# A change to a kernel

A Trainium2 kernel in raw Bass. Each change is traced through the code before it is run; then its result is given, and at the end why.

## The inputs

The reference program's inputs, by name, type and shape:

~~~text
x: float32 [4, 256, 256]
ctx_512: float32 [4, 256, 64]
L0_attn_Wq: float32 [256, 256]
L0_attn_Wk: float32 [256, 64]
L0_attn_Wv: float32 [256, 64]
L0_attn_Wo: float32 [256, 256]
L0_xattn_Wq: float32 [256, 256]
L0_xattn_Wkv_expand: float32 [512, 64]
L0_xattn_Wout: float32 [256, 256]
L0_ffn_gate_w: float32 [8, 256]
L0_ffn_w_gate: float32 [8, 256, 176]
L0_ffn_w_up: float32 [8, 256, 176]
L0_ffn_w_down: float32 [8, 176, 256]
L0_ffn_sw_gate: float32 [256, 176]
L0_ffn_sw_up: float32 [256, 176]
L0_ffn_sw_down: float32 [176, 256]
~~~

## The kernel

This version passes the check below. Parts that the changes do not touch are left out, as marked.

~~~python
from contextlib import ExitStack
import concourse.bass as bass
from concourse import mybir
ALU = mybir.AluOpType
ACT = mybir.ActivationFunctionType
F32 = mybir.dt.float32
BF16 = mybir.dt.bfloat16
F32R = mybir.dt.float32r
I32 = mybir.dt.int32
U32 = mybir.dt.uint32
AX = mybir.AxisListType
P = 128
B, S, E = 4, 256, 256
T = B * S
NT = T // P
KC = E // P
H1, G1, D1 = 32, 8, 8
H2, D2, LAT = 16, 16, 64
HG = 4
NX, F = 8, 176
FT = (NX + 1) * F
FC = (FT + P - 1) // P
FCR = NX * F // P
FL = FT - (FC - 1) * P
DOWN_CUT = FC // 2
PARTS = 3
Q_PART = (0, 1, 2, 0, 1, 0)
K_PART = (0, 0, 0, 1, 1, 2)
STACK = len(Q_PART)
ROWS = P - PARTS
EPS = 1e-5
RSQRT_GUESS = 0x5F3759DF
NEWTON = 3
NBANK = 8
NPLACE = 3
N_WEIGHTS = 6
LAG_Q2 = 13
DOWN_LAG = 2
NHID = DOWN_LAG + 1
MISC = NBANK - 1
VBANK = 6
GROUPS = [(0, b, g) for b in range(B) for g in range(G1)] + [(1, b, g) for b in range(B) for g in range(H2 // HG)]
PER = (G1, H2 // HG)
DH = (D1, D2)
NK = (G1, H2)
NH = (H1, H2)
class Timeline:
    def __init__(self):
        self.pass1, self.pass2 = {}, {}
        self.items = {}
        self.chain = {}
        self.afterwards = {}
        for b in range(1, B):
            s = PER[0] * (b - 1) + 1
            for i, kind in enumerate(("q1", "k1", "v1")):
                self.add(s + i, 1, (kind, b))
            self.slow_split(s + 1, "q1", b)
            self.fast_split(s + 1, "k1", b)
            self.hook(s + 3, "stack_first", b)
        for b in range(B):
            s = PER[0] * b + 5
            self.add(s, 1, ("k2", b))
            self.slow_split(s + 1, "k2", b)
            self.add(s + 1, 1, ("v2", b))
        for i in range(N_WEIGHTS):
            self.hook(PER[0] + 7 + 3 * i, "weights", i)
        ready = {(0, b): 0 for b in range(B)}
        p1 = p2 = -1
        n = 0
        while n < len(GROUPS):
            a, b, _ = GROUPS[n]
            for i in range(PER[a]):
                p1 = max(p1 + 1, ready[a, b])
                self.pass1[p1] = n + i
            self.hook(p1 + 1, "negmax", a, b)
            self.items.setdefault((p1 + 2, 0), []).insert(0, ("neg", a, b))
            self.hook(p1 + 2, "stack_neg", a, b)
            p2 = max(p2, p1 + 3)
            for i in range(PER[a]):
                p2 = p2 + 1
                self.pass2[p2] = n + i
                if i % HG == HG - 1:
                    self.hook(p2 + 1, "put", n + i - HG + 1)
            s = p2 + 1
            i = B * a + b + NPLACE
            if B <= i < 2 * B:
                self.hook(s, "stack_k2", i - B)
            self.hook(s + 1, "fetch", a, b)
            self.late(s + 3, "scale", a, b)
            self.add(s + 5, 0, ("out", a, b))
            self.late(s + 5, "stats", a + 1, b)
            self.hook(s + 6, "newton", a + 1, b)
            self.late(s + 7, "norm", a + 1, b)
            self.add(s + 9, 0, ("turn", a + 1, b))
            self.add(s + 10, 0, ("q2" if a == 0 else "router", b))
            if a == 0:
                self.fast_split(s + 10, "q2", b)
                ready[1, b] = s + LAG_Q2
            else:
                self.late(s + 10, "gates_a", b)
                self.late(s + 11, "gates_b", b)
                self.add(s + 12, 0, ("gates", b))
            n += PER[a]
        self.attn_steps = p2 + 2
        self.moe0 = self.attn_steps
        self.steps = self.moe0 + 2 * FC + DOWN_LAG
    def slow_split(self, s, *piece):
        self.hook(s, "rest", *piece)
        self.hook(s, "middle", *piece)
        self.hook(s + 1, "split", *piece)
        self.hook(s + 1, "store", *piece)
    def fast_split(self, s, *piece):
        self.late(s, "split", *piece)
        self.hook(s + 1, "store", *piece)
    def late(self, s, *what):
        self.afterwards.setdefault(s, []).append(what)
    def hook(self, s, *what):
        self.chain.setdefault(s, []).append(what)
    def add(self, s, slot, what):
        self.items.setdefault((s, slot), []).append(what)
def rsqrt_steps(eng, link, y, v, t, done=None):
    for k in range(NEWTON):
        link(eng.tensor_tensor(t, y, y, ALU.mult))
        link(eng.tensor_tensor(t, t, v, ALU.mult))
        link(eng.tensor_scalar(t, t, -0.5, 1.5, ALU.mult, ALU.add))
        last = eng.tensor_tensor(y, y, t, ALU.mult)
        if done is None or k < NEWTON - 1:
            link(last)
        else:
            last.then_inc(done, 1)
def decoder_kernel(nc, x, w_first, w_small, w_latent, w_up, w_down, w_down_last, out):
    line = Timeline()
    with ExitStack() as stack:
        def sb(name, shape, dt=F32):
            return stack.enter_context(nc.sbuf_tensor(name, shape, dt))
        def sem(name):
            return stack.enter_context(nc.semaphore(name))
        def sems(name, n):
            return [sem(f"{name}{i}") for i in range(n)]
        def scratch(name, shape, dt):
            return nc.dram_tensor(name, shape, dt, kind="Internal").ap()
# ... lines 142 to 144 left out
        ps = stack.enter_context(nc.psum_tensor("ps", [P, NBANK, 512], F32))
        psb = ps[:, :, :].bitcast(BF16)
        res = sb("res", [P, NT, E])
        xnT = sb("xnT", [P, KC, T])
        stats = sb("stats", [P, 4, 2, 6])
        mean_var = sb("mean_var", [P, 4, 2, 2])
        var_eps = sb("var_eps", [P, 4, 2])
        rstd = sb("rstd", [P, 4, 2])
        newton = sb("newton", [P, 4, 2])
        w_small_s = sb("w_small_s", [P, KC, 3 * E + NX])
        wo_s = [w_small_s[:, :, 0:E], w_small_s[:, :, 2 * E:3 * E]]
# ... lines 156 to 159 left out
        NQKV = E + 2 * G1 * D1
# ... lines 161 to 174 left out
        with nc.sbuf_tensor("q_stack", [P, H1, NPLACE, S], BF16) as q_stack:
            pass
        with ExitStack() as later_use:
            def sb_later(name, shape):
                return later_use.enter_context(nc.sbuf_tensor(name, shape, F32R))
# ... lines 180 to 185 left out
        NPB = 2
# ... lines 187 to 196 left out
        xn_first = probs[:, :, :, :].rearrange("p a b c -> p (a b c)")[:, 0:B * 2 * E]\
            .rearrange("p (b h e) -> p b h e", b=B, h=2)
        xn = sb("xn", [P, 2, E])
        NRAW = 2 * HG
        o_raw = sb("o_raw", [P, NRAW, S])
# ... lines 202 to 229 left out
        s_xn = sem("xn_done")
        s_mm = sem("item_in_psum")
        s_item = sem("item_copied_out")
        s_split = [sem("split_by_vector"), sem("split_by_pool")]
        s_rest = sem("rest_of_piece")
        s_middle = sem("middle_of_piece")
        s_stats = sem("variance_and_guess")
        s_rstd = sem("rstd_done")
        s_parts_out = sems("parts_stored", NPB)
        s_qst = [sems("q0_stacked", B), sems("q1_stacked", B)]
# ... lines 240 to 270 left out
        s_hidhi = sem("hidden_first_halves")
        s_y = sem("result_done")
        s_out = sem("result_stored")
        seq_v = sem("vector_sequence")
        seq_p = sem("pool_sequence")
        def linker(eng, s):
            count = [0]
            def link(ins, n=1):
                count[0] += n
                ins.then_inc(s, n)
                eng.wait_ge(s, count[0])
                return ins
            return link
        first = [("turn", 0, 0), ("q1", 0), ("k1", 0), ("v1", 0)] + [("turn", 0, b) for b in range(1, B)]
        later = []
        for s in range(line.steps):
            later += line.items.get((s, 0), []) + line.items.get((s, 1), [])
        number_of = {it: k for k, it in enumerate(first + later)}
        def by_pool(piece):
            return piece[0] == "k2" or (piece[0] == "q1" and piece[1] > 0)
        pieces = [it for it in first + later if it[0] in ("q1", "k1", "q2", "k2")]
        piece_of = {p: i for i, p in enumerate(pieces)}
        splitter = [1 if by_pool(p) else 0 for p in pieces]
        split_no = [splitter[:i + 1].count(splitter[i]) for i in range(len(pieces))]
        n_stores = {"q1": KC, "q2": KC, "k1": PARTS, "k2": PARTS * KC}
        def stores_until(i):
            return sum(n_stores[pieces[k][0]] for k in range(i % NPB, i + 1, NPB))
        def chains(kind):
            found = [w[1:] for s in range(line.steps) for w in line.chain.get(s, []) + line.afterwards.get(s, [])
                     if w[0] == kind]
            return {w: i for i, w in enumerate(found)}
        order = {k: chains(k) for k in ("negmax", "scale", "gates_a", "gates_b")}
        norm_of = {(0, b): b for b in range(B)} | {w: B + i for w, i in chains("norm").items()}
        NORM_ORDER = {k: ab for ab, k in norm_of.items()}
        last_group = {GROUPS[n][:2]: n for n in range(len(GROUPS))}
        def head_slots(n):
            a, _, g = GROUPS[n]
            return slice(g, H1, G1) if a == 0 else slice(HG * g, HG * g + HG)
        def place_of(a, b):
            return (B * a + b) % NPLACE
        def x_views(hf):
            tok = slice(512 * hf, 512 * hf + 512)
            return x_half[0][:, :, tok], x_half[1][:, :, tok], xnT[:, :, tok]
        def up_views(n):
            fc = n % FC
            m = FL if fc == FC - 1 else P
            return *(u[:, n % 2, :, :, 0:m] for u in up_half), up_s[:, :, :, P * fc:P * fc + m]
        def down_views(n):
            fc = n % FC
            r = FL if fc == FC - 1 else P
            return *(d[0:r, n % 2, :] for d in down_half), down[0:r, fc, :]
        def hid_views(n):
            r = FL if n % FC == FC - 1 else P
            return *(h[0:r, n % NHID, :] for h in hid_half), hidden[0:r, n % 2, :]
        def splits_x(c):
            return {-1: 0, FC - 1: 1}.get(c)
        block = stack.enter_context(nc.Block())
        @block.sync
        def _(sp):
            def load_x(b):
                sp.dma_start(res[:, 2 * b:2 * b + 2, :], x[b].rearrange("(h p) e -> p h e", p=P)).then_inc(s_x[b], 16)
            load_x(0)
            sp.dma_start(wqkv[:, :, :], w_first).then_inc(s_wqkv, 16)
# ... lines 334 to 337 left out
            def store_ones(k):
                sp.wait_ge(s_onesrow, 1)
                sp.wait_ge(s_kzero, k + 1)
                sp.dma_start(k_stack[ROWS:P, G1 * k:G1 * k + G1, :, :].rearrange("p h c t -> p (h c) t"),
                             ones[:, None, :].to_broadcast([PARTS, G1 * NPLACE, S])).then_inc(s_ones[k], 16)
            store_ones(0)
            def store_parts(piece):
                kind, b = piece
                i = piece_of[piece]
                a = 0 if kind in ("q1", "k1") else 1
                dram = (q_dram if kind[0] == "q" else k_dram)[a]
                rows = min(P, dram.shape[1])
                buf = i % NPB
# ... lines 351 to 361 left out
            def stored(piece):
                i = piece_of[piece]
                sp.wait_ge(s_parts_out[i % NPB], 16 * stores_until(i))
            def place_free(a, b):
                i = B * a + b - NPLACE
                if i >= 0:
                    sp.wait_ge(s_p2, 2 * last_group[i // B, i % B] + 2)
            def load_q(a, b):
                d = DH[a]
                tok = slice(b * S, b * S + S)
                r = 0
                for n in range(PARTS, 0, -1):
                    sp.dma_start(q_stack[r:r + n * d, 0:NH[a], place_of(a, b), :],
                                 q_dram[a][0:n, :, tok].rearrange("j (d h) t -> (j d) h t", d=d))\
                      .then_inc(s_qst[a][b], 16)
                    r += n * d
            def load_k(a, b):
                d = DH[a]
                sp.dma_start(k_stack[0:STACK * d, 0:NK[a], place_of(a, b), :],
                             k_dram[a][:, :, b * S:b * S + S].rearrange("j (d h) t -> (j d) h t", d=d))\
                  .then_inc(s_kst[a][b], 16)
            def stack_first(b):
                stored(("q1", b))
                place_free(0, b)
                sp.wait_ge(s_qzero, min(b + 1, NPLACE))
                load_q(0, b)
                stored(("k1", b))
                sp.wait_ge(s_kzero, 1)
                load_k(0, b)
# ... lines 391 to 394 left out
            for s in range(line.steps):
                for what, *arg in line.chain.get(s, []):
                    if what == "store":
                        store_parts(tuple(arg))
                        if arg[0] == "q2":
                            b = arg[1]
                            stored(("q2", b))
                            place_free(1, b)
                            load_q(1, b)
                    if what == "weights":
                        i, = arg
                        if i < 2 * KC:
                            w, c = divmod(i, KC)
                            sp.dma_start(up_s[:, w, c, :], w_up[:, w, c, :]).then_inc(s_moe, 16)
                        elif i < 2 * KC + 1:
                            sp.dma_start(down[:, 0:DOWN_CUT, :], w_down[:, 0:DOWN_CUT, :]).then_inc(s_moe, 16)
                            sp.wait_ge(s_const, 1)
                            for p in range(1, PARTS):
                                sp.dma_start(select[NX * p:NX * p + NX, :], select[0:NX, :]).then_inc(s_sel, 16)
                        else:
                            sp.dma_start(down[:, DOWN_CUT:FC - 1, :], w_down[:, DOWN_CUT:FC - 1, :])\
                              .then_inc(s_moe, 16)
                            sp.dma_start(down[0:FL, FC - 1, :], w_down_last).then_inc(s_moe, 16)
                    if what == "stack_first":
                        stack_first(*arg)
                    if what == "stack_k2":
                        b, = arg
                        stored(("k2", b))
                        place_free(1, b)
                        load_k(1, b)
                    if what == "put":
                        n0, = arg
                        a, b, g0 = GROUPS[n0]
                        d = DH[a]
# ... lines 429 to 434 left out
                    if what == "stack_neg":
                        a, b = arg
                        i = order["negmax"][a, b]
                        sp.wait_ge(s_item, number_of["neg", a, b] + 1)
                        for p in range(PARTS):
                            sp.dma_start(q_stack[ROWS + p:ROWS + p + 1, 0:NH[a], place_of(a, b), :],
                                         neg_T[0:NH[a], i % 2, p, :]).then_inc(s_nst[a][b], 16)
                    if what == "fetch":
                        a, b = arg
                        i = order["scale"][a, b]
                        d = DH[a]
                        for n0 in range(last_group[a, b] + 1 - PER[a], last_group[a, b], HG):
                            sp.wait_ge(s_put[n0 // HG], 16 * HG)
                        if i >= 1:
                            sp.wait_ge(s_scaled, i)
                            sp.wait_ge(s_mm, number_of["out", (i - 1) // B, (i - 1) % B] + 1)
                        sp.dma_start(r_T[:, :], o_dram[a][b, d:d + 1].to_broadcast([d // KC, NH[a], S]))\
                          .then_inc(s_rT, 16)
                        sp.dma_start(o_T[:, :, :], o_dram[a][b, 0:d].rearrange("(c d) h t -> (d h) c t", c=KC))\
                          .then_inc(s_oT, 16)
                if s - line.moe0 in (FC + DOWN_LAG - 1, 2 * FC + DOWN_LAG - 1):
                    hf = (s - line.moe0) // FC - 1
                    for k in range(2):
                        sp.wait_ge(s_y, 2 * hf + k + 1)
                        sp.dma_start(out[2 * hf + k].rearrange("(h p) e -> p h e", p=P),
                                     res[:, 4 * hf + 2 * k:4 * hf + 2 * k + 2, :]).then_inc(s_out, 16)
            sp.wait_ge(s_out, 16 * B)
        def piece_views(piece):
            i = piece_of[piece]
            rows, chunks = (G1 * D1, 1) if piece[0] == "k1" else (P, KC)
            return exact[0:rows, i % NPB, 0:chunks, :], *(parts[0:rows, i % NPB, j, 0:chunks, :]
                                                          for j in range(PARTS))
        def split(eng, link, piece):
            r, hi, mid_, lo = piece_views(piece)
            eng.wait_ge(s_item, number_of[piece] + 1)
            link(eng.tensor_tensor(r, r, hi, ALU.subtract))
            link(eng.tensor_copy(mid_, r))
            eng.tensor_tensor(lo, r, mid_, ALU.subtract).then_inc(s_split[0], 1)
        @block.gpsimd
        def _(pool):
# ... lines 475 to 499 left out
            for s in range(line.steps):
# ... lines 501 to 505 left out
                        pool.affine_select(out=blk, in_=blk, compare_op=ALU.is_ge, fill=0.0, base=0,
                                           pattern=[[0, HG], [1, P]], channel_multiplier=-1).then_inc(s_keep, 1)
                c = s - line.moe0
                if -1 <= c < 2 * FC - 1:
                    hi, lo, w = up_views(c + 1)
                    pool.wait_ge(s_uphi, c + 2)
                    if c >= 1:
                        pool.wait_ge(s_u, c)
                    pool.tensor_tensor(lo, w, hi, ALU.subtract).then_inc(s_uplo, 1)
                if 1 <= c <= 2 * FC:
                    hi, lo, w = down_views(c - 1)
                    pool.wait_ge(s_dnhi, c)
                    if c >= 3:
                        pool.wait_ge(s_down, c - 2)
                    pool.tensor_tensor(lo, w, hi, ALU.subtract).then_inc(s_dnlo, 1)
                for what, *arg in line.chain.get(s, []):
                    piece = tuple(arg)
                    if what == "rest":
                        r, hi, _, _ = piece_views(piece)
                        pool.wait_ge(s_item, number_of[piece] + 1)
                        pool.tensor_tensor(r, r, hi, ALU.subtract).then_inc(s_rest, 1)
                    if what == "split" and by_pool(piece):
                        r, _, mid_, lo = piece_views(piece)
                        pool.wait_ge(s_middle, split_no[piece_of[piece]])
                        pool.tensor_tensor(lo, r, mid_, ALU.subtract).then_inc(s_split[1], 1)
                    if what == "newton":
                        k = norm_of[piece]
                        pool.wait_ge(s_stats, k - B + 1)
                        v, y, t = (z[:, k % 4, :] for z in (var_eps, rstd, newton))
                        rsqrt_steps(pool, link, y, v, t, s_rstd)
        @block.scalar
        def _(act):
            def copy(dst, src, scale=None):
                return act.activation(dst, src, ACT.Copy, scale=scale) if scale else act.copy(dst, src)
            def copy_item(it):
                if it[0] == "out":
                    return
                k = number_of[it]
                bank = k % NBANK if k < len(first) else MISC
                act.wait_ge(s_mm, k + 1)
                kind = it[0]
                if kind == "turn":
                    b = it[2]
                    last = copy(xnT[:, :, b * S:b * S + S], ps[:, bank, :].rearrange("p (c t) -> p c t", c=KC))
                elif kind in ("q1", "q2", "k1", "k2"):
                    i = piece_of[it]
                    buf = i % NPB
                    rows, chunks = (G1 * D1, 1) if kind == "k1" else (P, KC)
                    scale = {"q1": D1 ** -0.5, "q2": D2 ** -0.5}.get(kind)
                    if i >= NPB:
                        j = i - NPB
                        act.wait_ge(s_split[splitter[j]], split_no[j])
                        act.wait_ge(s_parts_out[buf], 16 * stores_until(j))
                    src = ps[0:rows, bank, 0:chunks * S].rearrange("p (c t) -> p c t", c=chunks)
                    copy(exact[0:rows, buf, 0:chunks, :], src, scale)
                    last = copy(parts[0:rows, buf, 0, 0:chunks, :], src, scale)
                elif kind == "v1":
                    b = it[1]
                    act.wait_ge(s_vones, 1)
                    last = copy(v_head[0][:, 2 * b:2 * b + 2, :, 0:D1],
                                ps[:, bank, 0:2 * G1 * D1].rearrange("p (t g d) -> p t g d", t=2, d=D1))
                elif kind == "v2":
                    b = it[1]
                    act.wait_ge(s_vones, 2)
                    last = copy(v_head[1][:, 2 * b:2 * b + 2, :, 0:D2],
                                ps[:, bank, :].rearrange("p (t h d) -> p t h d", t=2, d=D2))
                elif kind == "neg":
                    a, b = it[1:]
# ... lines 574 to 577 left out
                    last = copy(neg_T[0:NH[a], i % 2, :, :],
                                psb[0:NH[a], bank, 0:PARTS * S].rearrange("p (j t) -> p j t", j=PARTS))
                elif kind == "router":
                    last = copy(logits[:, :, :], ps[:, bank, 0:2 * NX].rearrange("p (t e) -> p t e", t=2))
                else:
                    b = it[1]
                    last = copy(gates_T[:, b * S:b * S + S], psb[0:PARTS * NX, bank, 0:S])
                last.then_inc(s_item, 1)
            for it in first:
                copy_item(it)
            for s in range(line.steps):
                for it in line.items.get((s, 0), []):
                    copy_item(it)
                n = line.pass2.get(s)
                if n is not None:
                    act.wait_ge(s_p2, 2 * n + 1)
                    if n >= 2:
                        act.wait_ge(s_pv, n - 1)
                    act.activation(probs[:, n % 2, 0, :], ps[:, 3, :], ACT.Exp).then_inc(s_exp, 1)
                for it in line.items.get((s, 1), []):
                    copy_item(it)
                if n is not None:
                    act.wait_ge(s_p2, 2 * n + 2)
                    act.activation(probs[:, n % 2, 1:3, :], ps[:, 4:6, :], ACT.Exp).then_inc(s_exp, 1)
                before = line.pass2.get(s - 1)
                if before is not None:
                    act.wait_ge(s_pv, before + 1)
                    if before >= NRAW:
                        act.wait_ge(s_put[(before - NRAW) // HG], 16 * HG)
                    copy(o_raw[:, before % NRAW, :], ps[:, VBANK, 0:S]).then_inc(s_raw, 1)
                c = s - line.moe0
                if 0 <= c < 2 * FC:
                    rows = FL if c % FC == FC - 1 else P
                    act.wait_ge(s_g, c + 1)
                    if c >= 2:
                        act.wait_ge(s_hid, c - 1)
                    act.activation(silu[0:rows, c % 2, :], ps[0:rows, c % 2, :], ACT.Silu).then_inc(s_silu, 1)
                if splits_x(c) is not None:
                    hf = splits_x(c)
                    act.wait_ge(s_p2, 2 * len(GROUPS))
                    act.wait_ge(s_item, number_of["turn", 2, 2 * hf + 1] + 1)
                    hi, _, x_ = x_views(hf)
                    copy(hi, x_).then_inc(s_xhi, 1)
# ... lines 621 to 634 left out
                if 0 <= c < 2 * FC:
# ... lines 636 to 640 left out
                    copy(hi, h_).then_inc(s_hidhi, 1)
                for what, *arg in line.chain.get(s, []):
                    if what == "middle":
                        piece = tuple(arg)
                        r, _, mid_, _ = piece_views(piece)
                        act.wait_ge(s_rest, split_no[piece_of[piece]])
                        copy(mid_, r).then_inc(s_middle, 1)
                for what, *arg in line.afterwards.get(s, []):
                    if what == "gates_a":
                        act.wait_ge(s_ga, order["gates_a"][tuple(arg)] + 1)
                        act.activation(expd[:, :, :], shifted[:, :, :], ACT.Exp).then_inc(s_gexp, 1)
        @block.vector
        def _(dve):
            link = linker(dve, seq_v)
            def variance(k, b):
                for h in range(2):
                    last = dve.bn_stats(stats[:, k % 4, h, :], res[:, 2 * b + h, :])
                link(last)
                for h in range(2):
                    last = dve.bn_aggr(mean_var[:, k % 4, h, :], stats[:, k % 4, h, :])
                link(last)
                link(dve.tensor_scalar(var_eps[:, k % 4, :], mean_var[:, k % 4, :, 1], EPS, None, ALU.add))
            def guess(v, y):
                link(dve.tensor_scalar(y.bitcast(I32), v.bitcast(I32), 1, None, ALU.arith_shift_right))
                return dve.tensor_scalar(y.bitcast(I32), y.bitcast(I32), -1, RSQRT_GUESS, ALU.mult, ALU.add)
            def rsqrt(k0, k1):
                v, y, t = (z[:, k0:k1, :] for z in (var_eps, rstd, newton))
                link(guess(v, y))
                rsqrt_steps(dve, link, y, v, t)
            def normed(k, b, dst):
                for h in range(2):
                    last = dve.tensor_scalar(dst[:, h, :], res[:, 2 * b + h, :], mean_var[:, k % 4, h, 0:1],
                                             rstd[:, k % 4, h:h + 1], ALU.subtract, ALU.mult)
                last.then_inc(s_xn, 1)
            def gates(b):
                i = order["gates_b"][b,]
                total, inv, den, rden = (small[:, k, :] for k in range(4))
                dve.wait_ge(s_gexp, i + 1)
                link(dve.tensor_reduce(total, expd[:, :, :], AX.X, ALU.add))
                link(dve.reciprocal(inv, total))
                link(dve.tensor_tensor(prob[:, :, :], expd[:, :, :], inv[:, :, None].to_broadcast([P, 2, NX]),
                                       ALU.mult))
                for h in range(2):
                    link(dve.max(top[:, h, :], prob[:, h, :]))
                for h in range(2):
                    link(dve.max_index(top_at[:, h, :], top[:, h, :], prob[:, h, :]))
                link(dve.tensor_copy(top_f[:, :, :], top_at[:, :, 0:2]))
                link(dve.tensor_tensor(den, top[:, :, 0], top[:, :, 1], ALU.add))
                link(dve.reciprocal(rden, den))
                link(dve.tensor_tensor(top_w[:, :, :], top[:, :, 0:2], rden[:, :, None].to_broadcast([P, 2, 2]),
                                       ALU.mult))
                for h in range(2):
                    for k, gate in enumerate((gate0, gate1)):
                        link(dve.tensor_scalar(gate[:, h, :], number[:, :], top_f[:, h, k:k + 1],
                                               top_w[:, h, k:k + 1], ALU.is_equal, ALU.mult))
                link(dve.tensor_tensor(gate0[:, :, :], gate0[:, :, :], gate1[:, :, :], ALU.add))
                hi, mi, lo = (gate_parts[:, :, j, :] for j in range(PARTS))
                link(dve.tensor_copy(hi, gate0[:, :, :]))
                link(dve.tensor_tensor(gate1[:, :, :], gate0[:, :, :], hi, ALU.subtract))
                link(dve.tensor_copy(mi, gate1[:, :, :]))
                dve.tensor_tensor(lo, gate1[:, :, :], mi, ALU.subtract).then_inc(s_gp, 1)
            dve.wait_ge(s_x[0], 16)
            variance(0, 0)
            rsqrt(0, 1)
            normed(0, 0, xn_first[:, 0])
            for b in range(1, B):
                dve.wait_ge(s_x[b], 16)
                variance(b, b)
            rsqrt(1, B)
            normed(1, 1, xn_first[:, 1])
            split(dve, link, ("q1", 0))
            split(dve, link, ("k1", 0))
            for b in range(2, B):
                normed(b, b, xn_first[:, b])
            for s in range(line.steps):
                for what, *arg in line.chain.get(s, []):
                    if what == "negmax":
                        a, b = arg
                        i = order["negmax"][a, b]
                        w = 2 * NH[a]
                        m, r = rowmax[:, i % 2, 0:w], neg_rest[:, i % 2, 0:w]
                        hi, mi, lo = (neg_parts[:, i % 2, j, 0:w] for j in range(PARTS))
                        dve.wait_ge(s_max, 2 * last_group[a, b] + 2)
                        link(dve.tensor_scalar(m, m, -1.0, None, ALU.mult))
                        link(dve.tensor_copy(hi, m))
                        link(dve.tensor_tensor(r, m, hi, ALU.subtract))
                        link(dve.tensor_copy(mi, r))
                        dve.tensor_tensor(lo, r, mi, ALU.subtract).then_inc(s_neg, 1)
                n = line.pass1.get(s)
                if n is not None:
                    a, b, g = GROUPS[n]
                    i = order["negmax"][a, b]
                    m = rowmax[:, i % 2, :]
                    hs = head_slots(n)
                    dve.wait_ge(s_p1, 2 * n + 1)
                    dve.tensor_reduce(m[:, 0:NH[a]][:, hs], ps[:, 0, :].rearrange("p (h k) -> p h k", h=HG),
                                      AX.X, ALU.max).then_inc(s_max, 1)
                    dve.wait_ge(s_p1, 2 * n + 2)
                    dve.tensor_reduce(m[:, NH[a]:2 * NH[a]][:, hs],
                                      ps[:, 1:3, :].rearrange("p u (h k) -> p h u k", h=HG),
                                      AX.XY, ALU.max).then_inc(s_max, 1)
                for what, *arg in line.afterwards.get(s, []):
                    if what == "scale":
                        a, b = arg
                        i = order["scale"][a, b]
                        dve.wait_ge(s_rT, 16 * (i + 1))
                        link(dve.reciprocal(r_T[:, :], r_T[:, :]))
                        dve.wait_ge(s_oT, 16 * (i + 1))
                        dve.tensor_tensor(o_T[:, :, :], o_T[:, :, :], r_T[:, None, :].to_broadcast([P, KC, S]),
                                          ALU.mult).then_inc(s_scaled, 1)
                    if what == "split":
                        split(dve, link, tuple(arg))
                    if what == "stats":
                        a, b = arg
                        k = norm_of[a, b]
                        i = number_of["out", a - 1, b]
                        dve.wait_ge(s_mm, i + 1)
                        tiles = res[:, 2 * b:2 * b + 2, :]
                        dve.tensor_tensor(tiles, tiles, ps[:, MISC, :].rearrange("p (h e) -> p h e", h=2), ALU.add)\
                           .then_inc(s_item, 1)
                        dve.wait_ge(s_item, i + 1)
                        variance(k, b)
                        guess(var_eps[:, k % 4, :], rstd[:, k % 4, :]).then_inc(s_stats, 1)
                    if what == "norm":
                        a, b = arg
                        k = norm_of[a, b]
                        dve.wait_ge(s_rstd, k - B + 1)
                        if k > B:
                            dve.wait_ge(s_mm, number_of[("turn",) + NORM_ORDER[k - 1]] + 1)
                        normed(k, b, xn)
                    if what == "gates_a":
                        b, = arg
                        dve.wait_ge(s_item, number_of["router", b] + 1)
                        link(dve.tensor_reduce(small[:, 0, :], logits[:, :, :], AX.X, ALU.max))
                        dve.tensor_tensor(shifted[:, :, :], logits[:, :, :],
                                          small[:, 0, :, None].to_broadcast([P, 2, NX]), ALU.subtract)\
                            .then_inc(s_ga, 1)
                    if what == "gates_b":
                        gates(*arg)
                c = s - line.moe0
                if splits_x(c) is not None:
                    hi, lo, x_ = x_views(splits_x(c))
                    dve.wait_ge(s_xhi, splits_x(c) + 1)
                    dve.tensor_tensor(lo, x_, hi, ALU.subtract).then_inc(s_xlo, 1)
                if 0 <= c < 2 * FC:
                    fc = c % FC
                    rows = FL if fc == FC - 1 else P
                    hi, lo, h_ = hid_views(c)
                    dve.wait_ge(s_silu, c + 1)
                    dve.wait_ge(s_u, c + 1)
                    if c >= 1:
                        dve.wait_ge(s_hid, c)
                    if c >= 2:
                        dve.wait_ge(s_hidhi, c - 1)
                        dve.wait_ge(s_h, c - 1)
                    if fc < FCR:
                        link(dve.tensor_tensor(mid[:, :], silu[:, c % 2, :], ps[:, 2 + c % 2, :], ALU.mult))
                        dve.wait_ge(s_e, FCR * (c // FC) + fc + 1)
                        dve.tensor_tensor(h_, mid[:, :], ps[:, 4, :], ALU.mult).then_inc(s_hid, 1)
                    else:
                        dve.tensor_tensor(h_, silu[0:rows, c % 2, :], ps[0:rows, 2 + c % 2, :], ALU.mult)\
                           .then_inc(s_hid, 1)
                    dve.wait_ge(s_hidhi, c + 1)
# ... lines 804 to 806 left out
                if c in (FC + DOWN_LAG - 1, 2 * FC + DOWN_LAG - 1):
                    hf = c // FC - 1
                    dve.wait_ge(s_down, FC * (hf + 1))
                    for k in range(2):
                        tiles = res[:, 4 * hf + 2 * k:4 * hf + 2 * k + 2, :]
                        dve.tensor_tensor(tiles, ps[:, 5 + k, :].rearrange("p (t e) -> p t e", t=2), tiles,
                                          ALU.add).then_inc(s_y, 1)
        @block.tensor
        def _(pe):
            def mm(dst, lhsT, rhs, start=True, stop=True):
                return pe.matmul(dst, lhsT, rhs, start=start, stop=stop)
            def three_passes(dst, pairs, start=True, stop=True, **more):
                todo = [(a[i], b[j]) for a, b in pairs for i, j in ((0, 0), (0, 1), (1, 0))]
                for k, (a, b) in enumerate(todo):
                    last = pe.matmul(dst, a, b, start=start and k == 0, stop=stop and k == len(todo) - 1, **more)
                return last
            def item(it):
                k = number_of[it]
                bank = k % NBANK if k < len(first) else MISC
                if k >= len(first):
                    pe.wait_ge(s_item, k)
                elif k >= NBANK:
                    pe.wait_ge(s_item, k - NBANK + 1)
                kind = it[0]
                dst = ps[:, bank, :]
                if kind == "turn":
                    _, a, b = it
                    src = xn_first[:, b] if a == 0 else xn
                    pe.wait_ge(s_xn, norm_of[a, b] + 1)
                    for h in range(2):
                        for c in range(KC):
                            last = pe.transpose(dst[:, S * c + P * h:S * c + P * h + P], src[:, h, P * c:P * c + P],
                                                ident[:, :])
                elif kind in ("q1", "q2", "k1"):
                    b = it[1]
                    pe.wait_ge(s_item, number_of["turn", 1 if kind == "q2" else 0, b] + 1)
                    w, m, c0 = {"q1": (wqkv, P, 0), "k1": (wqkv, G1 * D1, E), "q2": (wq2, P, 0)}[kind]
                    for n in range(1 if kind == "k1" else KC):
                        for c in range(KC):
                            last = mm(dst[0:m, S * n:S * n + S], w[:, c, c0 + m * n:c0 + m * n + m],
# ... lines 847 to 873 left out
                elif kind == "out":
                    _, a, b = it
                    pe.wait_ge(s_scaled, order["scale"][a, b] + 1)
                    for h in range(2):
                        for c in range(KC):
                            last = mm(dst[:, E * h:E * h + E], o_T[:, c, P * h:P * h + P], wo_s[a][:, c, :],
                                      c == 0, c == KC - 1)
                elif kind == "router":
                    b = it[1]
                    pe.wait_ge(s_item, number_of["turn", 2, b] + 1)
                    for h in range(2):
                        t = 2 * b + h
                        for c in range(KC):
                            last = mm(dst[:, NX * h:NX * h + NX], xnT[:, c, P * t:P * t + P], gate_T[:, c, :],
                                      c == 0, c == KC - 1)
                else:
                    b = it[1]
                    pe.wait_ge(s_gp, order["gates_b"][b,] + 1)
                    for h in range(2):
                        last = pe.transpose(psb[0:PARTS * NX, bank, P * h:P * h + P],
                                            gate_parts[:, h, :, :].rearrange("p j e -> p (j e)"), identb[:, :])
                last.then_inc(s_mm, 1)
            def scores_max(n, blocks):
                a, b, g = GROUPS[n]
# ... lines 898 to 900 left out
                for bank, qb, kb in blocks:
                    if qb == kb:
                        mm(ps[:, bank, :], identb[:, :], mask[:, None, :].to_broadcast([P, HG, P]), True, False)
                    for j, h in enumerate(heads):
                        last = mm(ps[:, bank, P * j:P * j + P],
# ... lines 906 to 938 left out
            for it in first:
                item(it)
            pe.wait_ge(s_item, len(first))
            pe.wait_ge(s_mask, 1)
            pe.wait_ge(s_ones[0], 16)
            pe.wait_ge(s_latent, 16)
            pe.wait_ge(s_small, 16)
            for s in range(line.steps):
# ... lines 947 to 983 left out
                if 0 <= c < 2 * FC:
                    hf, fc = divmod(c, FC)
                    m = FL if fc == FC - 1 else P
                    if fc == 0:
                        pe.wait_ge(s_item, number_of["gates", 2 * hf + 1] + 1)
                        pe.wait_ge(s_xlo, hf + 1)
                    xs = x_views(hf)
# ... lines 991 to 1017 left out
def by_dim(w, heads):
    return w.reshape(w.shape[0], heads, -1).transpose(0, 2, 1).reshape(w.shape[0], -1)
def rows_on_partitions(w):
    return w.reshape(-1, P, w.shape[1]).transpose(1, 0, 2)
def kernel(x, ctx_512, L0_attn_Wq, L0_attn_Wk, L0_attn_Wv, L0_attn_Wo, L0_xattn_Wq, L0_xattn_Wkv_expand,
# ... lines 1023 to 1051 left out
    for name, a in arrays.items():
        given[f"in_{name}"] = a = np.ascontiguousarray(a)
        args.append(nc.dram_tensor(f"in_{name}", a.shape, mybir.dt.from_np(a.dtype), kind="ExternalInput").ap())
    args.append(nc.dram_tensor("out", (B, S, E), F32, kind="ExternalOutput").ap())
# ... lines 1056 to 1059 left out
~~~

## The check

Each version is built for the chip and then run in the instruction-level simulator with its race detector on. The run must end, and the outputs must be finite and agree with the reference within bounds. A version can fail by a data race, a semaphore race, a deadlock, NaN or inf, wrong values, a read of memory that it has not written, or a refusal by the build. The simulator fills memory that was never written with NaN and refuses most reads of bytes that still belong to an earlier tile.

## Change 1, to the kernel above

~~~diff
--- before.py
+++ after.py
@@ -34,7 +34,8 @@
 NBANK = 8
 NPLACE = 3
 N_WEIGHTS = 6
-LAG_Q2 = 13
+URGENT = [(0, B - 2), (0, B - 1), (1, 0), (1, 1)]
+LATER = {(1, B - 2): 3, (1, B - 1): 2}
 DOWN_LAG = 2
 NHID = DOWN_LAG + 1
 MISC = NBANK - 1
@@ -85,21 +86,32 @@
             i = B * a + b + NPLACE
             if B <= i < 2 * B:
                 self.hook(s, "stack_k2", i - B)
-            self.hook(s + 1, "fetch", a, b)
-            self.late(s + 3, "scale", a, b)
-            self.add(s + 5, 0, ("out", a, b))
-            self.late(s + 5, "stats", a + 1, b)
-            self.hook(s + 6, "newton", a + 1, b)
-            self.late(s + 7, "norm", a + 1, b)
-            self.add(s + 9, 0, ("turn", a + 1, b))
-            self.add(s + 10, 0, ("q2" if a == 0 else "router", b))
+            if (a, b) in URGENT:
+                self.hook(s, "fetch", a, b)
+                self.late(s + 2, "scale", a, b)
+                self.add(s + 3, 1, ("out", a, b))
+                self.hook(s + 4, "whole_norm", a + 1, b)
+                self.add(s + 5, 0, ("turn", a + 1, b))
+                s += 5
+            else:
+                s += LATER.get((a, b), 0)
+                self.hook(s + 1, "fetch", a, b)
+                self.late(s + 3, "scale", a, b)
+                self.add(s + 5, 0, ("out", a, b))
+                self.late(s + 5, "stats", a + 1, b)
+                self.hook(s + 6, "newton", a + 1, b)
+                self.late(s + 7, "norm", a + 1, b)
+                self.add(s + 9, 0, ("turn", a + 1, b))
+                s += 10
             if a == 0:
-                self.fast_split(s + 10, "q2", b)
-                ready[1, b] = s + LAG_Q2
+                self.add(s, 1, ("q2", b))
+                self.fast_split(s, "q2", b)
+                ready[1, b] = s + 3
             else:
-                self.late(s + 10, "gates_a", b)
-                self.late(s + 11, "gates_b", b)
-                self.add(s + 12, 0, ("gates", b))
+                self.add(s, 1, ("router", b))
+                self.late(s, "gates_a", b)
+                self.late(s + 1, "gates_b", b)
+                self.add(s + 2, 0, ("gates", b))
             n += PER[a]
         self.attn_steps = p2 + 2
         self.moe0 = self.attn_steps
@@ -295,12 +307,13 @@
         n_stores = {"q1": KC, "q2": KC, "k1": PARTS, "k2": PARTS * KC}
         def stores_until(i):
             return sum(n_stores[pieces[k][0]] for k in range(i % NPB, i + 1, NPB))
-        def chains(kind):
+        def chains(*kinds):
             found = [w[1:] for s in range(line.steps) for w in line.chain.get(s, []) + line.afterwards.get(s, [])
-                     if w[0] == kind]
+                     if w[0] in kinds]
             return {w: i for i, w in enumerate(found)}
         order = {k: chains(k) for k in ("negmax", "scale", "gates_a", "gates_b")}
-        norm_of = {(0, b): b for b in range(B)} | {w: B + i for w, i in chains("norm").items()}
+        norm_of = {(0, b): b for b in range(B)} | {w: B + i for w, i in chains("norm", "whole_norm").items()}
+        newton_of = chains("newton")
         NORM_ORDER = {k: ab for ab, k in norm_of.items()}
         last_group = {GROUPS[n][:2]: n for n in range(len(GROUPS))}
         def head_slots(n):
@@ -530,7 +543,7 @@
                         pool.tensor_tensor(lo, r, mid_, ALU.subtract).then_inc(s_split[1], 1)
                     if what == "newton":
                         k = norm_of[piece]
-                        pool.wait_ge(s_stats, k - B + 1)
+                        pool.wait_ge(s_stats, newton_of[piece] + 1)
                         v, y, t = (z[:, k % 4, :] for z in (var_eps, rstd, newton))
                         rsqrt_steps(pool, link, y, v, t, s_rstd)
         @block.scalar
@@ -699,6 +712,19 @@
                 link(dve.tensor_tensor(gate1[:, :, :], gate0[:, :, :], hi, ALU.subtract))
                 link(dve.tensor_copy(mi, gate1[:, :, :]))
                 dve.tensor_tensor(lo, gate1[:, :, :], mi, ALU.subtract).then_inc(s_gp, 1)
+            def residual(a, b):
+                i = number_of["out", a - 1, b]
+                dve.wait_ge(s_mm, i + 1)
+                tiles = res[:, 2 * b:2 * b + 2, :]
+                dve.tensor_tensor(tiles, tiles, ps[:, MISC, :].rearrange("p (h e) -> p h e", h=2), ALU.add)\
+                   .then_inc(s_item, 1)
+                dve.wait_ge(s_item, i + 1)
+                variance(norm_of[a, b], b)
+            def norm_rows(a, b):
+                k = norm_of[a, b]
+                if k > B:
+                    dve.wait_ge(s_mm, number_of[("turn",) + NORM_ORDER[k - 1]] + 1)
+                normed(k, b, xn)
             dve.wait_ge(s_x[0], 16)
             variance(0, 0)
             rsqrt(0, 1)
@@ -726,6 +752,11 @@
                         link(dve.tensor_tensor(r, m, hi, ALU.subtract))
                         link(dve.tensor_copy(mi, r))
                         dve.tensor_tensor(lo, r, mi, ALU.subtract).then_inc(s_neg, 1)
+                    if what == "whole_norm":
+                        residual(*arg)
+                        k = norm_of[tuple(arg)]
+                        rsqrt(k % 4, k % 4 + 1)
+                        norm_rows(*arg)
                 n = line.pass1.get(s)
                 if n is not None:
                     a, b, g = GROUPS[n]
@@ -751,23 +782,12 @@
                     if what == "split":
                         split(dve, link, tuple(arg))
                     if what == "stats":
-                        a, b = arg
-                        k = norm_of[a, b]
-                        i = number_of["out", a - 1, b]
-                        dve.wait_ge(s_mm, i + 1)
-                        tiles = res[:, 2 * b:2 * b + 2, :]
-                        dve.tensor_tensor(tiles, tiles, ps[:, MISC, :].rearrange("p (h e) -> p h e", h=2), ALU.add)\
-                           .then_inc(s_item, 1)
-                        dve.wait_ge(s_item, i + 1)
-                        variance(k, b)
+                        residual(*arg)
+                        k = norm_of[tuple(arg)]
                         guess(var_eps[:, k % 4, :], rstd[:, k % 4, :]).then_inc(s_stats, 1)
                     if what == "norm":
-                        a, b = arg
-                        k = norm_of[a, b]
-                        dve.wait_ge(s_rstd, k - B + 1)
-                        if k > B:
-                            dve.wait_ge(s_mm, number_of[("turn",) + NORM_ORDER[k - 1]] + 1)
-                        normed(k, b, xn)
+                        dve.wait_ge(s_rstd, newton_of[tuple(arg)] + 1)
+                        norm_rows(*arg)
                     if what == "gates_a":
                         b, = arg
                         dve.wait_ge(s_item, number_of["router", b] + 1)
~~~

### Trace

1. The hunks in order.
 - Constants: `LAG_Q2` goes; `URGENT` holds (0,2), (0,3), (1,0), (1,1); `LATER` is {(1,2): 3, (1,3): 2}.
 - Timeline: urgent groups get fetch at s, scale s+2, out s+3 slot 1, `whole_norm` s+4 (chain), turn s+5 slot 0. All q2/router items move to slot 1.
 - `chains(*kinds)`: `norm_of` numbers norm and whole_norm together; `newton_of` numbers newton alone.
 - Pool: the wait on `s_stats` uses `newton_of`.
 - Vector: `residual`, `norm_rows` and a `whole_norm` branch; stats and norm call the helpers; the `s_rstd` wait uses `newton_of`.

2. Pass-2 schedule. PER = (8, 4), GROUPS ordered (0,0)…(0,3), (1,0)…(1,3). For (0,0): pass 1 at 0..7, negmax hook 8, neg at 9, p2 = max(-1, 10) then incremented, so pass 2 at 11..18. s = p2+1 = 19.
 (0,1): pass 1 at 8..15, p2 = max(18,18), pass 2 at 19..26, s = 27. (0,2): 27..34, s = 35. (0,3): pass 1 24..31, pass 2 35..42, s = 43.

3. Layer-0 events.
 (0,0), not urgent, s=19: fetch 20, scale 22, out 24 slot 0, stats 24, newton 25, norm 26, turn 28, then s=29: q2 at 29 slot 1, split 29, store 30, ready 32.
 (0,1), s=27: fetch 28, scale 30, out 32, stats 32, newton 33, norm 34, turn 36, q2 37, ready 40.
 (0,2), urgent, s=35: fetch 35, scale 37, out 38 slot 1, whole_norm 39, turn 40, q2 40 slot 1, ready 43.
 (0,3), s=43: fetch 43, scale 45, out 46, whole_norm 47, turn 48, q2 48, ready 51.

4. Layer-1 events. (1,0): pass 1 p1 = max(32, 32): 32..35, neg 37, p2 = max(42, 38), pass 2 43..46, s=47. Urgent: fetch 47, scale 49, out 50, whole_norm 51, turn 52, router 52, gates_a 52, gates_b 53, gates 54.
 (1,1): pass 1 max(36,40): 40..43, pass 2 47..50, s=51: fetch 51, scale 53, out 54 slot 1, whole_norm 55, turn 56, router 56, gates 58.
 (1,2): pass 1 44..47, p2 = max(50,50), pass 2 51..54, s=55, then +3 = 58: fetch 59, scale 61, out 63, stats 63, newton 64, norm 65, turn 67, router 68, gates 70.
 (1,3): pass 1 p1 = max(48, 51) = 51..54, p2 = max(54,57) = 57, pass 2 58..61, s=62+2=64: fetch 65, scale 67, out 69, stats 69, newton 70, norm 71, turn 73, router 74, gates_a 74, gates_b 75, gates 76. attn_steps = 63, moe0 = 63.

5. FT = 9·176 = 1584, FC = 13. MoE c = s-63; second half begins c=13, s=76. Is the MoE start consistent with the gates it needs? At fc=0 of half 0 the tensor engine waits for gates (1, b=1), step 58: earlier than 63. Half 1 waits gates b=3, whose item is at 76 slot 0. The body printed at c=13 is step 76; the item loop lies in left-out lines 947 to 983, yet slot 0 items come first on the scalar engine. In the old code gates for (1,3) fell at s+12 = about 74 plus; so it is the new margin that needs testing. `splits_x(c)`: c=12 maps to half 1, s=75, waiting on turn (2,3), issued at 73 on tensor and copied at 73 on scalar. Closed: 73 < 75.

6. Item order, which gives `number_of` and the `s_item` chain. The steps in order: q2 0 (29), out 0,1 (32), turn (36), q2 1 (37), out 0,2 (38), turn 40, q2 2 40, out 0,3 46, turn 48, q2 3 48, out 1,0 50, turn 52, router 52, out 1,1 54, turn 56, router 56. Then gates 54 slot 0 precedes out (1,1) at 54 slot 1. gates 58, out 63, turn 67, router 68, out 69, gates 70, turn 73, router 74, gates 76. Others interleave: k2 at s=8b+5 (5,13,21,29) slot 1 and v2 a step later; q1..v1 for b=1..3 at 1..3, 9..11, 17..19; negs at 9,17,25,33, 37, 45, 49, 56. The scalar copies in the same order, and out is incremented by the vector engine.

7. Is an increment of `s_item` from the vector engine ordered against scalar's? `pe.wait_ge(s_item, k)` before each later item makes one item in flight at a time, and scalar waits `s_mm >= k+1`, so item k's copy is strictly after k-1's increment. `dve.wait_ge(s_item, i+1)` in `residual` follows its own increment. Closed by `pe.wait_ge(s_item, k)`.

8. Does the vector engine reach `whole_norm` without a cycle? Step 39: chain runs there, and no pass 1 falls in step 39. (0,2) out at 38 slot 1 on tensor needs `s_scaled` 3 from step 37 late: earlier on vector. Item k needs all earlier items: q2 1 at 37, copied by scalar at 37 slot 1, whose exact buffer waits on prior splits. Between 38 and 39 no item intervenes: k2 at 29, v2 30, neg (1,0) at 37. Turn (1,2) at step 40 waits on `s_xn`, incremented in step 39's chain.

9. Could the chain order at step 39 or 47 put whole_norm against a negmax? At 55: negmax (1,2) was hooked at p1+1 = 48; (1,3) at 55. So step 55 has negmax (1,3) and whole_norm (1,1). Hook order: whole_norm (1,1) was appended first (n earlier). negmax waits `s_max`, from pass 1 at 54 on the same engine. No item waits inside the negmax. neg (1,3) at 56 slot 0 is `insert(0)`, ahead of turn (2,1) at 56; tensor needs `s_neg` from step 55. Closed.
 The negmax for (1,1) is hooked at 44, for (1,0) at 36.

10. Vector work at step 46: does pass 1 of step 46 wait on tensor, which in turn waits on vector at a later step? Tensor at 46 slot 1 runs out (0,3), needing scaled 4 at vector step 45. Tensor pass 1 for step 47 sits after out at 46. Step 47 vector waits out (s_mm), issued at tensor 46. Fine.

11. k2 and v2 on bank MISC. k2 split: slow_split at s+1. q2 at 29 slot 1 and k2 (3) at 29 slot 1: `add` appends; k2 items are added first in the constructor, then q2. So the order at 29 is k2(3), q2(0). In the old code q2 sat in slot 0, ahead of k2(3). The pieces list therefore becomes … k2(3), q2(0), whereas formerly q2(0), k2(3). The scalar copy of q2(0) at 29 uses buffer i%2 and waits on piece i-2; that is the piece before k2(3).

12. Piece order: q1 0, k1 0, q1 1 (1), k1 1 (2), k2 0 (5), q1 2 (9), k1 2 (10), k2 1 (13), q1 3 (17), k1 3 (18), k2 2 (21), k2 3 (29), q2 0 (29), q2 1 (37), q2 2 (40), q2 3 (48). Indices 0..15. q2 0 is i=12, j=10 = k2 2 (step 21, split by 22, stored at 22): done. Vector's split of q2(0) is late at 29, and pool's of k2(3) at chain 30. Sync at 30 has hooks rest, middle (30), then split/store of k2 3 at 31 (slow_split is called with s+1=30; store at 31). Store of q2 0 is at 30.

13. So sync stores q2(0), piece 12, at 30 and k2(3), piece 11, at 31: inverted but in different buffers, 0 and 1. `s_parts_out` is per buffer, `stores_until` sums per buffer, so buffer order is 10 then 12, and 11 then 13. Does `split_no` hold? Splitters differ: k2 by pool, q2 by vector. But vector's `split` always increments `s_split[0]` and pool's `s_split[1]`; each in piece order. What of `s_rest`, used by pool pieces only: order q1 1, k2 0, …, matching hooks. Closed.

14. Buffer chain for q2 1 (i=13, j=11): waits k2 3's pool split and its stores at 31; q2 1 is copied at 37. q2 2 (i=14, step 40) waits q2 0's stores at 30; q2 3 (i=15, 48) waits q2 1's at 38. Closed.

15. Scalar's middle hook for k2 3 at step 30 needs pool rest at 30, needing `s_item` of k2 3, already copied at 29. No cycle.

16. `place_free` on sync. Place of (1,b) = (4+b)%3: predecessors i-3 = 1+b. load_q(1,0) at step 31 of `store` (hook 30) waits `s_p2` for (0,1), whose pass 2 ends at 26. load_q(1,1) at 38 waits (0,2), ending 34. load_q(1,2) at 41 waits (0,3) ending at 42! Step 41's store of q2 2 thus holds sync until tensor finishes step 42's pass 2.

17. Does anything sync must do at steps 41..42 come before tensor's step 42 can end? Sync's chain at 41 and 42: put for (0,3) groups: hooks at p2+1 with i%4=3: at 39 and 43. stack_neg: (1,0) at p1+2 = 37, done; (1,1) at 45. Scalar at step 42 waits `s_put[(before-8)//4]` for n=30 and earlier: before=30, group 22's put, hooked by 35/39 (group n=20..23 put at 35). Weights hooks at 15,18,…,30. Tensor at 42 runs pass 1 of (1,1), whose load_q was at 38 and load_k hook: stack_k2 for i=B*a+b+3, (0,1) gives i=4 → b=0 at s=27; (0,2) → b=1 at 35; (0,3) → b=2 at 43; (1,0) → b=3 at 47. stack_k2 b=1 was at 35. No cycle.

18. load_q(1,3), hook 49, waits (1,0), whose pass 2 ends at 46. Free. stack_k2 for b=3 at 47 waits `place_free(1,3)`, (1,0), ended 46.

19. Fetch at s, put at the same step. Puts hooked at p2+1 = s for the last half group; they are appended to the chain in the loop before `fetch`, so sync issues put then fetch. Fetch waits `s_put[n0//HG]` for both; put waits (left out) on `s_raw`, written by scalar at step s, after pass 2 of s. Sync then sits until scalar has done `before` at step s. Scalar at step 43 first does the Exp of step 43's pass 2, which relies on tensor. Does tensor's step 43 rely on sync at 43 after the put? stack_k2(2) at 43 is hooked after the puts and before fetch; used at pass 1 of (1,2), step 44. Closed.

20. Fetch also waits `s_scaled >= i` and `s_mm >= number_of["out", prev]+1`. i from `order["scale"]`: late lists by step: (0,0) 22, (0,1) 30, (0,2) 37, (0,3) 45, (1,0) 49, (1,1) 53, (1,2) 61, (1,3) 67: order 0..7, so `(i-1)//B` is right. For fetch (1,0) at 47: waits out(0,3) on tensor at 46. For (1,1) at 51: out (1,0) at tensor 50. (0,2) at 35: out (0,1) at 32. (1,2) at 59: out (1,1) at 54. All behind. `r_T` is overwritten only after scaled; closed.

21. Sync at 35 waits for scalar step 35's raw copy; are there sync jobs at 35 that tensor step 35 needs? stack_neg (1,0) is at 37. neg (0,3) at 33, stacked 33. Fine. At 47: neg(1,1): pass 1 ends 43, negmax 44, neg 45, stacked 45. (1,2): p1=47, negmax 48, stack 49. Fine. Fetch 51: put (1,1) also at 51; load_q(1,3) at 49. Fine.

22. `norm_of` order: chains walks chain + afterwards by step. norm (1,0) 26, norm (1,1) 34, whole (1,2) 39, whole (1,3) 47, (2,0) 51, (2,1) 55, norm (2,2) 65, (2,3) 71: k = 4..11. The slots k%4 run 0..3 twice. `newton_of`: (1,0) 25, (1,1) 33, (2,2) 64, (2,3) 70 → 0..3; s_stats from 24, 32, 63, 69 in that order; s_rstd likewise. Is s_rstd incremented by pool only? `rsqrt` in vector passes no `done`; closed.

23. `variance(k,b)` writes `stats[:, k%4]`. For k=10 (slot 2), step 63: previous use k=6, whole_norm on vector. `newton` slot 2 last written by vector at k=6, pool at 64 writes it after `s_stats`, incremented by vector after the linked rsqrt. Ordered. For k=8 (slot 0), vector's rsqrt at 51 writes `newton[:,0]`, written by pool at 25: s_rstd waited at 26 by vector. k=9 slot 1: pool 33, waited 34. In pool, is the last op's `done` after t's reads? The final tensor_tensor reads t and increments; closed.

24. `rsqrt(k%4, k%4+1)` views `z[:, k0:k1, :]`, [P,1,2]; `variance` links before. Last link in `rsqrt_steps` waits for y before `normed`. mean_var written under link(last) after two bn_aggr: the wait on the second covers the earlier one of the same FIFO engine too; it is an old shape. `normed` reads `res` after `residual`'s wait on i+1.

25. `norm_rows` waits turn of NORM_ORDER[k-1] via s_mm, so `xn` is free: k=6 waits turn (1,1) at 36. k=10 waits turn (2,1) at 56. Old waits kept; `xn_first` lies in probs, unused by k≥4.

26. `xnT` reuse: turn (2,b) overwrites xnT tokens read by q2(b). Scalar waits s_mm of a later item; tensor order covers that. turn (1,b) overwrites what q1/k1/v1 read and does k2/v2 read something else (left out lines 847–873)? Turn (1,b) order vs v2(b): turn (1,3) at 48, v2 3 at 30: earlier anyhow, and turn (1,0) at 28 is unchanged.

27. MISC bank 7 with MoE. Down banks 5, 6; the hidden gate bank 4; others 0..3. Bank 7 stays MISC. Moe starts 63 = p2+2; the last Exp of banks 3..6 is at 61 and VBANK raw at 62. Down matmuls write banks 5 and 6 at c≥2. Pool, MoE: Newton at 64, 70 in chain after up/down splits. The tensor engine during c needs pool's splits of c; pool's chain newton at 64 waits s_stats from vector at 63 "afterwards", before vector's c work. Good: vector at 63 late waits s_mm out (1,2), tensor 63 slot 0. Sync fetch 59/65 no dependency on moe.

28. Is `res` read at the output, half 0, with (2,0),(2,1) only: s_y at c=14, s=77. Half 0 residual tiles were updated at 51, 55. Half 1 stats at 63, 69.

29. x half 0 split at c=-1, s=62: waits turn (2,1) at 56. But `x_half` and the MoE aliases lie over later_use (lines 180–185 left out), overlaying q_stack. Scalar waits `s_p2 >= 2*len(GROUPS)`; the pool and up-split guards sit partly unseen, but their first step, c=-1, remains moe0-1. In old code moe0 = attn_steps similarly. Do o_T, r_T, xn alias? They are allocated separately as far as printed.

30. Half 1's router for (1,3) at 74: vector late gates_a at 74 waits s_item router; scalar copies it at 74 slot 1, before scalar's c=11 work and independent of vector 74's. Scalar slot 1 precedes silu. Tensor's slot 1 position lies in unseen lines; if it follows the step's MoE matmuls, those need vector only from earlier c's. Slot 1 in MoE steps is first used now: if tensor ran slot 1 only inside a pass-2 branch, the run could stall; but scalar's slot 1 loop is outside `if n is not None`. Earlier code had slot 1 items at steps 1..6 with no pass 2, so the tensor loop must serve them there.

31. The gates_a at 74, Exp in scalar "afterwards" at 74, gates_b at 75 vector, waiting s_gexp: ordered. At 52/53 and 56/57 likewise; `expd`, `small` reuse: vector serial, and `shifted` rewritten after s_gexp wait. gates_parts rewritten at 57 while gates item (0) transposed at 54: is there a wait? `gates` writes `hi` at 57 with no s_mm wait, but vector's router wait `s_item >= number_of router(1)+1` (step 56) follows gates 0 at 54 in item order. For (2): router at 68, gates at 70; between comes out (1,3) at 69, gates_b(2) at 69. For (3): router 74 follows gates(2) at 70. For (2) versus gates(1) at 58: router 68 is later. All closed by item order.

32. Item order at 69/70: gates(2) at 70 needs s_gp at vector late 69; the late list at 69 is ordered by append: (1,2) gates_b 69, then (1,3) stats 69. Vector runs gates_b first, then stats waiting out(1,3). Tensor out at 69 needs scaled from 67. Scalar Exp for gates_a at 68 late. Fine. At 67 late: scale (1,3) only; 71: norm; turn 73.

33. Steps total 63+26+2 = 91, past all hooks. Weighing: no fault was met. The riskiest access is the reuse of `newton`/`rstd` slots across pool and vector, closed by `dve.wait_ge(s_rstd, newton_of[tuple(arg)] + 1)` where pool used the slot first and by pool's wait on `s_stats` where vector did; next is the sync hold at step 41, which waits only on pass 2 through step 42. Unseen tensor, pool and store lines leave some doubt. The forecast is that the version passes.

Verdict before the run: it passes the check (chance of passing: 80 in 100).

### Result

The version passed the check.

## Why change 1 passed

A near version deadlocked:

~~~text
DeadlockException: Deadlock detected!
simulate(): machine quiescent with 16 timeline(s) still parked — deadlock:
  Core 0: ACT waits for PE, PE waits for ACT.
  Core 0: ACT is stuck at I-1454 (TensorCopy, kernel.py:552): item_in_psum (S
~~~

From that version to this one:

~~~diff
--- before.py
+++ after.py
@@ -36,5 +36,5 @@
 N_WEIGHTS = 6
 URGENT = [(0, B - 2), (0, B - 1), (1, 0), (1, 1)]
-LATER = {(1, B - 2): 3, (1, B - 1): 1}
+LATER = {(1, B - 2): 3, (1, B - 1): 2}
 DOWN_LAG = 2
 NHID = DOWN_LAG + 1
~~~

The fragile place is how `LATER` spaces the tails of (1,2) and (1,3), and `LATER = {(1, B - 2): 3, (1, B - 1): 2}` keeps it right. (1,2) has s = 55+3 = 58, so its router and gates_a fall at 68. (1,3) has s = 62+2 = 64, so its out and stats fall at 69. The router item thus precedes out in item order, and at 69 the vector engine runs gates_b, then stats.

With 1, out and stats of (1,3) move to 68. Out sits in slot 0 and the router in slot 1, so out has the lower number. Vector's late list at 68 holds gates_a before stats, because (1,2) was appended first.

gates_a waits for the router's `s_item`. The router's matmul waits `pe.wait_ge(s_item, k)`, which needs out's increment. `residual` makes that increment, under stats, behind gates_a. ACT waits for the router with `act.wait_ge(s_mm, k + 1)`.

The message shows ACT stuck at a TensorCopy on `item_in_psum`, with PE waiting on ACT. That copy is likely the router's; vector is not named in the printed lines. The rule comes from the code: an item's increment must not stand behind a wait for a later item on the same engine.

On a chip. No chip run of this version is shown, and a pass in the simulator leaves that open.

The trace in hindsight. Step 31 decided it: it places the router at 68, ahead of out (1,3) at 69. The trace did not see that one step less closes a cycle; step 33 called the `newton`/`rstd` reuse riskiest.

False words: step 5, "about 74 plus": the old (1,3) had s = 67, so gates at 79. Step 12, "split by 22, stored at 22": k2 2 is split and stored at 23; "pool's of k2(3) at chain 30": 31. Step 16, "load_q(1,0) at step 31": 30. Step 6's list leaves out out (0,0) at 24 and turn (1,0) at 28. Step 27, "the last Exp of banks 3..6": the Exps read `ps[:, 3, :]` and `ps[:, 4:6, :]`, banks 3 to 5; bank 6 is `VBANK`.

The pass settles for the simulator the doubts that rested on left-out lines: step 5's half-1 start at 76, step 29's aliasing, and the tensor slot 1 loop inferred in step 30.

To carry over. When a change to a timeline moves items that share one completion counter, check for each step where two chains meet that no engine waits for a later-numbered item before it makes an earlier item's increment; both the slot order and the append order of the late list decide this.
